# A change to a kernel

A Trainium2 kernel in Tile for eight cores. Each change is traced through the code before it is run; then its result is given, and at the end why.

## The inputs

From the reference program:

~~~python
kernel_name = 'mk_adaln_ffn_d2_seqx_r8_6ee376'
~~~

The reference program's inputs, by name, type and shape, before any split over the cores:

~~~text
x: bfloat16 [32, 128, 128]
fside_BxS_0: bfloat16 [32, 128]
cond_1024: bfloat16 [32, 128]
L0_cond_coeffs: bfloat16 [3, 3, 3]
L0_ffn_Wg: bfloat16 [128, 8]
L0_ffn_bg: bfloat16 [8]
L0_ffn_W1: bfloat16 [8, 128, 256]
L0_ffn_b1: bfloat16 [8, 256]
L0_ffn_W2: bfloat16 [8, 256, 128]
L0_ffn_b2: bfloat16 [8, 128]
L1_cond_Wx: bfloat16 [128, 128]
L1_cond_Wh: bfloat16 [128, 128]
L1_cond_b: bfloat16 [128]
L1_ffn_ln_scale: bfloat16 [128]
L1_ffn_ln_bias: bfloat16 [128]
L1_ffn_gate_w: bfloat16 [8, 128]
L1_ffn_Wg: bfloat16 [8, 128, 256]
L1_ffn_Wu: bfloat16 [8, 128, 256]
L1_ffn_Wd: bfloat16 [8, 256, 128]
L1_ffn_sWg: bfloat16 [128, 256]
L1_ffn_sWu: bfloat16 [128, 256]
L1_ffn_sWd: bfloat16 [256, 128]
~~~

## The kernel

This version passes the check below.

~~~python
import numpy as np
import ml_dtypes
from concourse import mybir
F32 = mybir.dt.float32
BF = mybir.dt.bfloat16
FP16 = mybir.dt.float16
AF = mybir.ActivationFunctionType
OP = mybir.AluOpType
AX = mybir.AxisListType
E = 8
D = 128
NB = 32
W = 2 * NB
SWEEPS = 5
POOL_E = (4, 5)
def input_shard_spec():
    b = ("core_a", "core_b", "hbm")
    return {
        "x": (b, None, None),
        "fside_BxS_0": (b, None),
        "cond_1024": (b, None),
    }
def _bc(ap, n):
    return ap.unsqueeze(len(ap.shape)).to_broadcast(list(ap.shape) + [n])
def _top2_gates(nc, pool, pre, lg, inv_t, eps, gt, w):
    v = nc.vector
    t3 = lambda n: pool.tile([128, 2, E], F32, name=pre + n)
    t2 = lambda n: pool.tile([128, 2], F32, name=pre + n)
    z, s2, rd = t2("z"), t2("s2"), t2("rd")
    mx, d, th, sel, den, ex, es = (t3(n) for n in "mx d th sel den ex es".split())
    for r in range(2):
        v.max(out=mx[:, r, :], in_=lg[:, r, :])
    yield
    w.tensor_tensor(d[:], lg, _bc(mx[:, :, 0], E), OP.subtract)
    yield
    v.tensor_tensor(sel[:], lg, _bc(mx[:, :, 1], E), OP.is_ge)
    yield
    nc.scalar.activation(th[:], d[:], AF.Tanh, scale=0.5 * inv_t)
    yield
    w.tensor_scalar(den[:], th[:], -1.0, 1.0, OP.mult, OP.add)
    v.reciprocal(den[:], den[:])
    yield
    w.tensor_scalar(ex[:], th[:], 1.0, None, OP.add)
    w.tensor_tensor(ex[:], ex[:], den[:], OP.mult)
    yield
    w.tensor_tensor(es[:], ex[:], sel[:], OP.mult)
    yield
    v.tensor_reduce(z[:], ex[:], AX.X, OP.add)
    v.tensor_reduce(s2[:], es[:], AX.X, OP.add)
    yield
    v.scalar_tensor_tensor(rd[:], z[:], float(eps), s2[:], OP.mult, OP.add)
    v.reciprocal(rd[:], rd[:])
    yield
    w.tensor_tensor(gt, es[:], _bc(rd[:], E), OP.mult)
    yield
def kernel(tc, ins, outs):
    nc = tc.nc
    out = outs[0]
    v, s, pe, g = nc.vector, nc.scalar, nc.tensor, nc.gpsimd
    const_np = np.zeros((128, 140), np.float32)
    const_np[:, :128] = np.eye(128)
    for n in range(4):
        for a in range(3):
            for b in range(3):
                r = n * 9 + a * 3 + b
                const_np[r, 128:132] = (a >= 1, a == 0, a == 2, a != 2)
                const_np[r, 132:136] = (b >= 1, b == 0, b == 2, b != 2)
                const_np[r, 136 + n] = 1
    const_d = nc.inline_tensor(const_np.astype(ml_dtypes.bfloat16), "constbf")
    with tc.sbuf_pool(name="const", bufs=1) as cp, tc.sbuf_pool(name="work", bufs=1) as wp, \
            tc.sbuf_pool(name="rot", bufs=3) as rp, tc.psum_pool(name="ps", bufs=1) as pp:
        def A(shape=(128, 512), dt=F32, name="pA"):
            return pp.tile(list(shape), dt, name=name, tag="A", bufs=5)
        s.preload_act_table(AF.Gelu)
        f, c = ins["fside_BxS_0"], ins["cond_1024"]
        FC = [cp.tile([36, 128], BF, name=f"FC{i}") for i in range(2)]
        nc.sync.dma_start(out=FC[1][:], in_=c[:, :].unsqueeze(1).to_broadcast([4, 9, 128]))
        CT = cp.tile([128, 140], BF, name="CT")
        nc.scalar.dma_start(out=CT[:], in_=const_d[:])
        nc.sync.dma_start(out=FC[0][:], in_=f[:, :].unsqueeze(1).to_broadcast([4, 9, 128]))
        I = CT[:, 0:128]
        mk = CT[0:36, 128:140]
        cf = cp.tile([36, 3], BF, name="cf")
        nc.gpsimd.dma_start(
            out=cf[:], in_=ins["L0_cond_coeffs"][:, :, :].rearrange("a b c -> (a b) c").unsqueeze(0).to_broadcast([4, 9, 3])
        )
        X = []
        for h in range(2):
            xt = cp.tile([128, 2, D], BF, name=f"X{h}")
            nc.scalar.dma_start(
                out=xt[:], in_=ins["x"][2 * h:2 * h + 2, :, :].flatten().rearrange("(p r d) -> p r d", p=128, r=2)
            )
            X.append(xt)
        W1 = cp.tile([128, E, 256], BF, name="W1")
        W2 = cp.tile([128, E, 2, D], BF, name="W2")
        w1v = ins["L0_ffn_W1"][:, :, :].rearrange("e d h -> d e h")
        w2v = ins["L0_ffn_W2"][:, :, :].rearrange("e (p c) d -> p e c d", c=2)
        b1r = cp.tile([8, 256], BF, name="b1r")
        b2r = cp.tile([8, D], BF, name="b2r")
        nc.sync.dma_start(out=b1r[:], in_=ins["L0_ffn_b1"][:, :])
        nc.sync.dma_start(out=W1[:, 0:4, :], in_=w1v[:, 0:4, :])
        nc.sync.dma_start(out=W2[:, 0:4], in_=w2v[:, 0:4])
        Wx = cp.tile([128, 128], BF, name="Wx")
        Wh = cp.tile([128, 128], BF, name="Wh")
        nc.sync.dma_start(out=Wx[:], in_=ins["L1_cond_Wx"][:, :])
        nc.sync.dma_start(out=Wh[:], in_=ins["L1_cond_Wh"][:, :])
        nc.sync.dma_start(out=W1[:, 4:8, :], in_=w1v[:, 4:8, :])
        nc.sync.dma_start(out=W2[:, 4:8], in_=w2v[:, 4:8])
        nc.sync.dma_start(out=b2r[:], in_=ins["L0_ffn_b2"][:, :])
        Wg0 = cp.tile([128, E], BF, name="Wg0")
        nc.gpsimd.dma_start(out=Wg0[:], in_=ins["L0_ffn_Wg"][:, :])
        dz = cp.tile([128, 512], BF, name="dz")
        v.memset(dz[:], 0.0)
        bgp = cp.tile([128, 2, E], BF, name="bgp")
        v.memset(bgp[:], 0.0)
        nc.gpsimd.dma_start(out=bgp[0:1, :, :], in_=ins["L0_ffn_bg"][:].unsqueeze(0).to_broadcast([2, E]).unsqueeze(0))
        gwr = cp.tile([8, 128], BF, name="gwr")
        nc.gpsimd.dma_start(out=gwr[:], in_=ins["L1_ffn_gate_w"][:, :])
        lnr = cp.tile([2, 128], BF, name="lnr")
        nc.gpsimd.dma_start(out=lnr[0:1, :], in_=ins["L1_ffn_ln_scale"][:].unsqueeze(0))
        nc.gpsimd.dma_start(out=lnr[1:2, :], in_=ins["L1_ffn_ln_bias"][:].unsqueeze(0))
        bpad = cp.tile([128, 128], BF, name="bpad")
        v.memset(bpad[:], 0.0)
        nc.gpsimd.dma_start(out=bpad[0:1, :], in_=ins["L1_cond_b"][:].unsqueeze(0))
        hc4 = cp.tile([4, 128], BF, name="hc4")
        nc.gpsimd.dma_start(out=hc4[:], in_=c[:, :])
        Wg = cp.tile([128, 9, 256], BF, name="Wg")
        Wu = cp.tile([128, 9, 256], BF, name="Wu")
        Wd = cp.tile([128, 9, 2, D], BF, name="Wd")
        nc.gpsimd.dma_start(out=Wg[:, 8, :], in_=ins["L1_ffn_sWg"][:, :])
        nc.gpsimd.dma_start(out=Wu[:, 8, :], in_=ins["L1_ffn_sWu"][:, :])
        nc.gpsimd.dma_start(out=Wd[:, 8], in_=ins["L1_ffn_sWd"][:, :].rearrange("(p c) d -> p c d", c=2))
        nc.gpsimd.dma_start(out=Wg[:, 0:8, :], in_=ins["L1_ffn_Wg"][:, :, :].rearrange("e d h -> d e h"))
        nc.gpsimd.dma_start(out=Wu[:, 0:8, :], in_=ins["L1_ffn_Wu"][:, :, :].rearrange("e d h -> d e h"))
        nc.gpsimd.dma_start(out=Wd[:, 0:8], in_=ins["L1_ffn_Wd"][:, :, :].rearrange("e (p c) d -> p e c d", c=2))
        e0 = cp.tile([128, 128], BF, name="e0")
        v.memset(e0[:], 0.0)
        v.memset(e0[0:1, :], 1.0)
        ones16 = cp.tile([128, 256], BF, name="ones16")
        v.memset(ones16[:], 1.0)
        one1 = cp.tile([128, 1], FP16, name="one1")
        v.memset(one1[:], 1.0)
        mh = cp.tile([128, 2], F32, name="mh")
        g.memset(mh[:], -0.5)
        m128 = cp.tile([128, 128], F32, name="m128")
        g.memset(m128[:], 1.0 / 128)
        F36 = cp.tile([36, 3, 128], BF, name="F36")
        G36 = cp.tile([36, 2, 256], BF, name="G36")
        b1T = cp.tile([128, 2, 8], F32, name="b1T")
        h0T = cp.tile([128, 4], FP16, name="h0T")
        class Half:
            pass
        a, b = Half(), Half()
        for h, z in enumerate((a, b)):
            z.h = h
            z.xT = cp.tile([128, 256], BF, name=f"xT{h}")
            z.dW = cp.tile([128, 256], BF, name=f"dW{h}")
            z.gt0 = cp.tile([128, 2, E], F32, name=f"gtA{h}")
            z.gt1 = cp.tile([128, 2, E], F32, name=f"gtB{h}")
            z.yT = cp.tile([128, 256], BF, name=f"yT{h}")
            z.xp = cp.tile([128, 256], FP16, name=f"xp{h}")
            z.H = cp.tile([128, 256], FP16, name=f"H{h}")
            z.ends = [cp.tile([128, 2, NB + 1], FP16, name=f"end{h}{i}") for i in range(2)]
            z.mine = cp.tile([128, 2, D], BF, name=f"mine{h}")
            z.oes = {}
        y1 = [wp.tile([36, 128], BF, name=f"y1{i}") for i in range(2)]
        y2 = [wp.tile([36, 128], BF, name=f"y2{i}") for i in range(2)]
        def warm(n):
            wz = A(name="wz")
            for _ in range(n):
                pe.matmul(wz[:], dz[:, 0:128], dz[:], start=True, stop=True)
        def powers():
            mf = wp.tile([36, 12], F32, name="mf")
            v.tensor_copy(mf[:], mk)
            s.activation(y1[0][:], FC[0][:], AF.Identity, scale=mf[:, 0:1], bias=mf[:, 1:2])
            s.activation(y2[0][:], FC[0][:], AF.Identity, scale=mf[:, 2:3], bias=mf[:, 3:4])
            v.tensor_scalar(y1[1][:], FC[1][:], mf[:, 4:5], mf[:, 5:6], OP.mult, OP.add)
            v.tensor_scalar(y2[1][:], FC[1][:], mf[:, 6:7], mf[:, 7:8], OP.mult, OP.add)
            gtab(0)
            gtab(1)
            for i in (2, 1, 0):
                v.scalar_tensor_tensor(F36[:, i, :], y1[0][:], cf[:, i:i + 1], y2[0][:], OP.mult, OP.mult)
        def gtab(n):
            gv = G36[:, n // 2].rearrange("p (c n q) -> p n c q", c=2, n=2)[:, n % 2]
            v.scalar_tensor_tensor(gv, y1[1][:].rearrange("p (q c) -> p c q", c=2), mk[:, 8 + n:9 + n],
                                   y2[1][:].rearrange("p (q c) -> p c q", c=2), OP.mult, OP.mult)
        def transp(z):
            wps = A((128, 256), BF, name="wps")
            for r in range(2):
                pe.transpose(wps[:, r * 128:(r + 1) * 128], X[z.h][:, r, :], I)
            s.copy(z.xT[:], wps[:])
        def cond(z):
            h = z.h
            P01 = pp.tile([128, 2, 256], F32, name="P01", tag="r", bufs=2)
            P2 = A((128, 256), name="P2") if h == 0 else pp.tile([128, 512], F32, name="P2", tag="r", bufs=2)[:, 0:256]
            for i in (2, 1, 0):
                pe.matmul(P2[:] if i == 2 else P01[:, i, :], F36[:, i, :], G36[:, h, :], start=True, stop=True)
            yield
            ta = wp.tile([128, 256], F32, name=f"ta{h}")
            v.tensor_tensor(ta[:], z.xT[:], P2[:], OP.mult)
            yield
            v.tensor_tensor(ta[:], ta[:], P01[:, 1, :], OP.add)
            yield
            v.tensor_tensor(ta[:], ta[:], z.xT[:], OP.mult)
            yield
            v.tensor_tensor(z.dW[:], ta[:], P01[:, 0, :], OP.add)
            yield
        def router0(z):
            h = z.h
            lp = A((128, 2, E), name="lp")
            pe.matmul(lp[:].rearrange("p r e -> p (r e)"), e0[:], bgp[:].rearrange("p r e -> p (r e)"), start=True,
                      stop=False, skip_group_check=True)
            for r in range(2):
                pe.matmul(lp[:, r, :], z.dW[:, r * 128:(r + 1) * 128], Wg0[:], start=False, stop=r == 1,
                          skip_group_check=True)
            lg = wp.tile([128, 2, E], F32, name=f"lg{h}")
            v.tensor_copy(lg[:], lp[:])
            yield
            yield from _top2_gates(nc, wp, f"a{h}", lg[:], 1.0 / 5.0, 1e-9, z.gt0[:], v)
            z.gb = wp.tile([128, 2, E], BF, name=f"gb0{h}")
            v.tensor_copy(z.gb[:], z.gt0[:])
            yield
        def gates_t(z):
            gTp = A((8, 256), name="gTp")
            for r in range(2):
                pe.matmul(gTp[:, r * 128:(r + 1) * 128], z.gb[:, r, :], I, start=True, stop=True)
            z.gT = wp.tile([8, 256], BF, name=f"gT{z.h}")
            v.tensor_copy(z.gT[:], gTp[:])
        def up0(z, e):
            z.u = A((128, 2, 256), name="u")
            z.hh = rp.tile([128, 2, 256], BF, name="h0", tag="h0")
            for cc in range(2):
                pe.matmul(z.u[:, cc, :], W1[:, e, cc::2], z.dW[:], start=True, stop=True)
        def gelu0(z, e, cc):
            s.activation(z.hh[:, cc, :], z.u[:, cc, :], AF.Gelu, bias=b1T[:, cc, e:e + 1])
        def down0(z, e, hh):
            if e % 2 == 0:
                z.oe = A((128, 2, 2, D), name="oe")
                z.oes[e] = z.oe
            for r in range(2):
                for cc in range(2):
                    pe.matmul(z.oe[:, e % 2, r, :], hh[:, cc, r * 128:(r + 1) * 128], W2[:, e, cc, :],
                              start=cc == 0, stop=cc == 1)
        def prod0(z, e, k=None):
            if k != 1:
                z.pr = rp.tile([128, 2, 2, D], BF, name="pr", tag="pr")
            if k is None:
                gv_ = z.gt0[:, :, e:e + 2].rearrange("p r e -> p e r")
                v.tensor_tensor(z.pr[:], z.oes[e][:], _bc(gv_, D), OP.mult)
            else:
                v.tensor_tensor(z.pr[:, k], z.oe[:, k], _bc(z.gt0[:, :, e + k], D), OP.mult)
        def accum0(z, pr, e, ks=(0, 1)):
            for k in ks:
                for r in range(2):
                    pe.matmul(z.yp[:, r * 128:(r + 1) * 128], pr[:, k, r, :], I, start=e + k + r == 0, stop=False,
                              skip_group_check=True)
        def experts0(z):
            z.yp = pp.tile([128, 256], F32, name="yp", tag="acc", bufs=1)
            up0(z, 0)
            cur = (z.u, z.hh)
            yield
            pend, prev = {}, None
            for e in range(E):
                z.u, z.hh = cur
                gelu0(z, e, 0)
                yield
                gelu0(z, e, 1)
                if e + 1 < E:
                    up0(z, e + 1)
                    nxt = (z.u, z.hh)
                if e:
                    down0(z, e - 1, prev)
                if e == 5:
                    gates_t(z)
                    accum0(z, pend.pop(0), 0)
                for p in ({2: (0,), 4: (2,), 6: (4,)}, {4: (0, 2), 6: (4,)})[z.h].get(e, ()):
                    prod0(z, p)
                    pend[p] = z.pr
                if e == 6:
                    accum0(z, pend.pop(2), 2)
                    pe.matmul(z.yp[:], b2r[:], z.gT[:], start=False, stop=False, skip_group_check=True)
                    z.ps = sweep_bank(z, False)
                prev = cur[1]
                cur = nxt
                if e == E - 1:
                    prod0(z, 6, 0)
                    accum0(z, pend.pop(4), 4)
                    z.tail = prev
                yield
        def tail0(z):
            down0(z, E - 1, z.tail)
            prod0(z, 6, 1)
            yield
            accum0(z, z.pr, 6, (0,))
            xp = A((128, 256), name="xp")
            pe.matmul(xp[:], Wx[:], z.xT[:], start=True, stop=False)
            pe.matmul(xp[:], bpad[:], ones16[:], start=False, stop=False)
            yield
            accum0(z, z.pr, 6, (1,))
            v.tensor_copy(z.yT[:], z.yp[:])
            yield
            yv = classes(z.yT)
            for ch in range(2):
                pe.matmul(z.ps[:, 2 * ch:2 * ch + 2], Wx[:], yv[:, ch], start=False, stop=False, skip_group_check=True)
            yield
            pe.matmul(xp[:], Wx[:], z.yT[:], start=False, stop=True)
            v.tensor_scalar(z.xp[:], xp[:], 60000.0, -60000.0, OP.min, OP.max)
            yield
        def classes(tile_):
            return tile_[:].rearrange("p (c n q ch) -> p ch c n q", c=2, n=2, ch=2)
        def step_bank():
            return pp.tile([128, 8, 2, NB], F32, name="step", tag="r", bufs=2)
        def sweep_bank(z, stop, ps=None):
            ps = step_bank() if ps is None else ps
            xv = classes(z.xT)
            for ch in range(2):
                pe.matmul(ps[:, 2 * ch:2 * ch + 2], Wx[:], xv[:, ch], start=ch == 0, stop=False, skip_group_check=True)
            pe.matmul(ps[:, 0:4], bpad[:], ones16[:], start=False, stop=stop, skip_group_check=True)
            return ps
        def cls(ap, k):
            return ap.rearrange("p (c n q ch) -> p c ch n q", c=2, n=2, ch=2)[:, k % 2, k // 2]
        def steps(z, ps, prev, last, end):
            for k in range(4):
                if prev is not None:
                    pe.matmul(ps[:, k], Wh[:], prev, start=False, stop=True, skip_group_check=True)
                if last:
                    dst = cls(z.H[:], k)
                elif k == 3:
                    dst = end[:, :, 1:1 + NB]
                else:
                    st = rp.tile([128, 2, NB], FP16, name="st", tag=f"st{z.h}")
                    dst = st[:]
                s.activation(dst, ps[:, k], AF.Tanh)
                prev = dst
                yield
        def guess(z):
            for i in range(2):
                g.tensor_copy(z.ends[i][:, :, 0:1], h0T[:, 2 * z.h:2 * z.h + 2].unsqueeze(2))
            yield from steps(z, sweep_bank(z, True, A((128, 8, 2, NB), name="gs")), None, False, z.ends[1])
        def rnn(z):
            for w in range(SWEEPS):
                if w == 0:
                    ps = z.ps
                else:
                    ps = step_bank()
                    xv = classes(z.xp)
                    for ch in range(2):
                        pe.matmul(ps[:, 2 * ch:2 * ch + 2], I, xv[:, ch], start=ch == 0, stop=False,
                                  skip_group_check=True)
                yield from steps(z, ps, z.ends[(w + 1) % 2][:, :, 0:NB], w == SWEEPS - 1, z.ends[w % 2])
        def consts1():
            cps = pp.tile([128, 512], F32, name="cps", tag="r", bufs=2)
            gwp, lnp, mean_p, cb_p = cps[:, 0:8], cps[:, 8:10], cps[:, 16:24], cps[:, 24:32]
            pe.matmul(gwp, gwr[:], I[0:8, 0:8], start=True, stop=True)
            pe.matmul(lnp, lnr[:], I[0:2, 0:2], start=True, stop=True)
            gw = cp.tile([128, 8], F32, name="gw")
            v.tensor_copy(gw[:], gwp)
            ln = cp.tile([128, 2], F32, name="ln")
            v.tensor_copy(ln[:], lnp)
            gs = cp.tile([128, 8], F32, name="gs")
            v.tensor_scalar(gs[:], gw[:], ln[:, 0:1], None, OP.mult)
            lnb = cp.tile([128, 128], F32, name="lnb")
            v.tensor_copy(lnb[:], ln[:, 1:2].to_broadcast([128, 128]))
            yield
            pe.matmul(mean_p, m128[:], gs[:], start=True, stop=True)
            pe.matmul(cb_p, lnb[:], gw[:], start=True, stop=True)
            gc = cp.tile([128, 8], F32, name="gc")
            v.tensor_tensor(gc[:], gs[:], mean_p, OP.subtract)
            v.tensor_copy(Rt[:, 0:8], gc[:])
            v.tensor_tensor(Rt[:, 9:17], gc[:], Rt[:, 0:8], OP.subtract)
            v.memset(Rt[:, 8:9], 1.0)
            v.tensor_copy(cb[:], cb_p)
            yield
        Rt = cp.tile([128, 17], BF, name="Rt")
        cb = cp.tile([128, 8], F32, name="cb")
        def router1(z):
            h = z.h
            hsq = wp.tile([128, 256], FP16, name=f"hsq{h}")
            v.tensor_tensor(hsq[:], z.H[:], z.H[:], OP.mult)
            yield
            rl = A((128, 2, 10), name="rl")
            for r in range(2):
                cs = slice(r * 128, (r + 1) * 128)
                pe.matmul(rl[:, r, 0:9], z.H[:, cs], Rt[:, 0:9], start=r == 0, stop=False, skip_group_check=True)
                pe.matmul(rl[:, r, 0:8], z.H[:, cs], Rt[:, 9:17], start=False, stop=False, skip_group_check=True)
                pe.matmul(rl[:, r, 9:10], hsq[:, cs], one1[:], start=False, stop=r == 1, skip_group_check=True)
            yield
            rs = wp.tile([128, 2, 10], F32, name=f"rs{h}")
            s.copy(rs[:], rl[:])
            mu2 = wp.tile([128, 2], F32, name=f"mu2{h}")
            g.tensor_tensor(mu2[:], rs[:, :, 8], rs[:, :, 8], OP.mult)
            g.tensor_scalar(mu2[:], mu2[:], -1.0 / 128, None, OP.mult)
            var = wp.tile([128, 2], F32, name=f"var{h}")
            g.tensor_tensor(var[:], rs[:, :, 9], mu2[:], OP.add)
            g.tensor_scalar(var[:], var[:], 1.0 / 128, 1e-5, OP.mult, OP.add)
            v.tensor_scalar(var[:], var[:], 1e-5, None, OP.max)
            rstd = wp.tile([128, 2], F32, name=f"rstd{h}")
            g.tensor_tensor(rstd[:], var[:], mh[:], OP.pow)
            lg = wp.tile([128, 2, E], F32, name=f"lgb{h}")
            g.tensor_tensor(lg[:], rs[:, :, 0:8], _bc(rstd[:], E), OP.mult)
            g.tensor_tensor(lg[:], lg[:], cb[:].unsqueeze(1).to_broadcast([128, 2, E]), OP.add)
            yield
            yield from _top2_gates(nc, wp, f"b{h}", lg[:], 1.0, 1e-5, z.gt1[:], g)
        ORDERS = [[8] + list(range(8)), list(range(8)) + [8]]
        def g1(z, e):
            z.gp = A((128, 2, 256), name="gp")
            for cc in range(2):
                pe.matmul(z.gp[:, cc, :], Wg[:, e, cc::2], z.H[:], start=True, stop=True)
        def u1(z, e):
            z.up = A((128, 2, 256), name="up")
            for cc in range(2):
                pe.matmul(z.up[:, cc, :], Wu[:, e, cc::2], z.H[:], start=True, stop=True)
        def experts1(z, rt):
            nxt = lambda n: [next(rt, None) for _ in range(n)]
            oe, pend, ts, wait = None, [], {}, []
            ORDER = ORDERS[z.h]
            n = len(ORDER)
            def acc():
                if z.acc is None:
                    z.acc = pp.tile([128, 2, D], F32, name="acc", tag="acc", bufs=1)
                    for r in range(2):
                        pe.matmul(z.acc[:, r, :], z.yT[:, r * 128:(r + 1) * 128], I, start=r == 0, stop=False,
                                  skip_group_check=True)
                return z.acc
            def accum(last):
                p = pend.pop(0)
                accf = acc()[:].rearrange("p r d -> p (r d)")
                for k in range(2):
                    pe.matmul(accf, I, p[:, k].rearrange("p r d -> p (r d)"), start=False, stop=last and k == 1,
                              skip_group_check=True)
            def prods():
                while wait:
                    pe_, po = wait.pop(0)
                    p = rp.tile([128, 2, 2, D], BF, name="pr1", tag="pr")
                    gv_ = z.gt1[:, :, pe_ - 1:pe_ + 1].rearrange("p r e -> p e r")
                    v.tensor_tensor(p[:], po[:], _bc(gv_, D), OP.mult)
                    pend.append(p)
            def down(j):
                nonlocal oe
                e, t = ORDER[j], ts.pop(j)
                if e == 8:
                    for r in range(2):
                        for cc in range(2):
                            pe.matmul(acc()[:, r, :], t[:, cc, r * 128:(r + 1) * 128], Wd[:, e, cc, :],
                                      start=False, stop=j == n - 1 and r + cc == 2, skip_group_check=True)
                    return
                if e % 2 == 0:
                    oe = A((128, 2, 2, D), name="oe1") if z.h == 0 else \
                        pp.tile([128, 2, 2, D], F32, name="oe1", tag="r", bufs=2)
                for r in range(2):
                    for cc in range(2):
                        pe.matmul(oe[:, e % 2, r, :], t[:, cc, r * 128:(r + 1) * 128], Wd[:, e, cc, :],
                                  start=cc == 0, stop=cc == 1)
                if e % 2 == 1:
                    wait.append((e, oe))
            done = 0
            z.acc = None
            next(rt)
            g1(z, ORDER[0])
            yield
            u1(z, ORDER[0])
            next(rt)
            yield
            next(rt)
            for i in range(n):
                e = ORDER[i]
                gp, up = z.gp, z.up
                sg = rp.tile([128, 2, 256], BF, name="sg", tag="sg")
                ts[i] = rp.tile([128, 2, 256], BF, name="t1", tag="t1", bufs=4)
                s.activation(sg[:], gp[:], AF.Silu)
                if i + 1 < n:
                    g1(z, ORDER[i + 1])
                nxt((0, 0, 1, 2, 1)[i] if i < 5 else 0)
                yield
                if e in POOL_E:
                    us = rp.tile([128, 2, 256], BF, name="us", tag="us")
                    s.copy(us[:], up[:])
                    g.tensor_tensor(ts[i][:], sg[:], us[:], OP.mult)
                else:
                    v.tensor_tensor(ts[i][:], sg[:], up[:], OP.mult)
                nxt((0, 0, 2, 1, 9)[i] if i < 5 else 0)
                if len(pend) > 1:
                    accum(False)
                lag = 2 if i and ORDER[i - 1] in POOL_E else 1
                while done <= i - lag:
                    down(done)
                    done += 1
                if i >= 4:
                    prods()
                if i + 1 < n:
                    u1(z, ORDER[i + 1])
                yield
            if ORDER[-1] == 8:
                prods()
                while pend:
                    accum(False)
                while done < n:
                    down(done)
                    done += 1
            else:
                while done < n:
                    down(done)
                    done += 1
                prods()
                yield
                while pend:
                    accum(len(pend) == 1)
            v.tensor_tensor(z.mine[:], z.acc[:], X[z.h][:], OP.add)
            yield
        def ship(z):
            h = z.h
            every = cp.tile([128, 8, 256], BF, name=f"every{h}")
            with tc.collective(replica_groups=[list(range(8))], shared_outs=[every[:]], sems=1) as cc_:
                (recv,) = cc_.sems
                cc_.remote_dma_broadcast_einops(every[:], z.mine[:].rearrange("p r d -> p (r d)"), remote_sem=recv,
                                                repeat="R p f -> S p R f")
                cc_.wait_inc(recv, 16, acquire=[every[:]])
            ov = out[:, :, :].rearrange("(R h n) t d -> h R (n t d)", R=8, h=2)[h].rearrange("R (p f) -> p R f", p=128)
            nc.sync.dma_start(out=ov, in_=every[:])
        def step(gen, n=1):
            ok = True
            for _ in range(n):
                ok = next(gen, 0) is None
            return ok
        def drain(*gens):
            gens = list(gens)
            while gens:
                gens = [q for q in gens if step(q)]
        ET = mybir.EngineType
        with tc.manual_schedule(engines={ET.PE, ET.Activation, ET.DVE}):
            warm(8)
            powers()
            transp(a)
            gtab(2)
            b1p = A((128, 2, 8), name="b1p")
            for cc in range(2):
                pe.matmul(b1p[:, cc, :], b1r[:, cc::2], I[0:8, 0:8], start=True, stop=True)
            transp(b)
            warm(1)
            ca = cond(a)
            step(ca)
            warm(4)
            cb_ = cond(b)
            step(ca, 1)
            gtab(3)
            drain(ca)
            v.tensor_copy(b1T[:], b1p[:])
            l0a, l0b = experts0(a), experts0(b)
            rt = router0(a)
            step(l0a, 2)
            step(rt, 1)
            step(l0a, 2)
            step(cb_)
            step(rt, 3)
            step(l0a, 1)
            step(cb_)
            drain(rt)
            h0p = A((128, 4), name="h0p")
            pe.matmul(h0p[:], hc4[:], I[0:4, 0:4], start=True, stop=True)
            v.tensor_scalar(h0T[:], h0p[:], 60000.0, -60000.0, OP.min, OP.max)
            step(l0a, 2)
            cs = consts1()
            step(cs)
            step(cb_, 1)
            step(l0a, 1)
            ga, gb = guess(a), guess(b)
            while step(ga):
                step(l0a)
                step(cb_)
            drain(cb_)
            rtb = router0(b)
            step(l0a, 2)
            step(cs)
            step(l0a, 2)
            step(l0b, 1)
            drain(l0a)
            ta, tb = tail0(a), tail0(b)
            ra, rb = rnn(a), rnn(b)
            step(ta)
            step(l0b, 1)
            step(ta)
            step(l0b, 1)
            step(ta)
            step(rtb, 1)
            step(l0b, 1)
            step(ta)
            step(ra)
            step(ta)
            step(l0b, 1)
            step(rtb, 1)
            step(ra)
            step(l0b, 1)
            step(rtb, 1)
            n = 0
            while step(ra):
                step(rtb, 4)
                if not step(l0b):
                    break
                n += 1
                if n in (2, 4, 5, 7):
                    step(gb)
            s.preload_act_table(AF.Silu)
            while step(tb):
                step(ra)
            while step(ra):
                warm(1)
                step(rb)
            l1a = experts1(a, router1(a))
            while step(l1a):
                if not step(rb):
                    break
            drain(rb)
            l1b = experts1(b, router1(b))
            step(l1b)
            while step(l1a):
                step(l1b, 2)
            step(l1b, 4)
            ship(a)
            drain(l1b)
            ship(b)
~~~

## The check

Each version is built for the chip and then run in the instruction-level simulator with its race detector on. The run must end, and the outputs must be finite and agree with the reference within bounds. A version can fail by a data race, a semaphore race, a deadlock, NaN or inf, wrong values, a read of memory that it has not written, or a refusal by the build. The simulator fills memory that was never written with NaN and refuses most reads of bytes that still belong to an earlier tile. Tile gives a tile its slot at its first write; tiles of one tag take their slots in the order in which the code first writes them, while other ready work may be reordered; a deadlock over slots is found when the kernel is built.

## Change 1, to the kernel above

~~~diff
--- before.py
+++ after.py
@@ -12,6 +12,7 @@
 NB = 32
 W = 2 * NB
 SWEEPS = 5
+TOL = 2.0 ** -9
 POOL_E = (4, 5)
 def input_shard_spec():
     b = ("core_a", "core_b", "hbm")
@@ -348,6 +349,63 @@
                         pe.matmul(ps[:, 2 * ch:2 * ch + 2], I, xv[:, ch], start=ch == 0, stop=False,
                                   skip_group_check=True)
                 yield from steps(z, ps, z.ends[(w + 1) % 2][:, :, 0:NB], w == SWEEPS - 1, z.ends[w % 2])
+        def verify(z):
+            d = wp.tile([128, 2, NB - 1], F32, name=f"vd{z.h}")
+            v.tensor_tensor(d[:], cls(z.H[:], 3)[:, :, 0:NB - 1], z.ends[SWEEPS % 2][:, :, 1:NB], OP.subtract)
+            yield
+            cn = wp.tile([128, 1], F32, name=f"vc{z.h}")
+            v.tensor_reduce(cn[:], d[:].rearrange("p n q -> p (n q)"), AX.X, OP.max, apply_absolute_value=True)
+            v.tensor_scalar(cn[:], cn[:], TOL, None, OP.is_le)
+            yield
+            vp = A((1, 1), name="vp")
+            pe.matmul(vp[:], cn[:], m128[:, 0:1], start=True, stop=True)
+            z.bad = wp.tile([1, 1], mybir.dt.int32, name=f"bad{z.h}")
+            v.tensor_scalar(z.bad[:], vp[:], 1.0, None, OP.is_lt)
+            yield
+        def redo(z):
+            flag = nc.values_load(z.bad[:], min_val=0, max_val=1)
+            B1 = lambda shape, name: pp.tile(shape, F32, name=name, tag="r", bufs=2)
+            with tc.If(flag != 0):
+                st = z.ends[SWEEPS % 2]
+                with tc.For_i(0, NB, 1):
+                    ps = B1([128, 8, 2, NB], "fs")
+                    xv = classes(z.xp)
+                    for ch in range(2):
+                        pe.matmul(ps[:, 2 * ch:2 * ch + 2], I, xv[:, ch], start=ch == 0, stop=False,
+                                  skip_group_check=True)
+                    prev = st[:, :, 0:NB]
+                    for k in range(4):
+                        pe.matmul(ps[:, k], Wh[:], prev, start=False, stop=True, skip_group_check=True)
+                        prev = cls(z.H[:], k)
+                        s.activation(prev, ps[:, k], AF.Tanh)
+                    v.tensor_copy(st[:, :, 1:1 + NB], prev)
+                drain(router1(z, lambda: B1([128, 2, 10], "frl")))
+                sa = wp.tile([128, 2, D], F32, name=f"fa{z.h}")
+                yb = B1([128, 2, D], "fy")
+                for r in range(2):
+                    pe.matmul(yb[:, r, :], z.yT[:, r * 128:(r + 1) * 128], I, start=True, stop=True)
+                v.tensor_tensor(sa[:], yb[:], X[z.h][:], OP.add)
+                fg = wp.tile([128, 2, 256], BF, name=f"fg{z.h}")
+                ft = wp.tile([128, 2, 256], BF, name=f"ft{z.h}")
+                for e in range(9):
+                    gp, up = B1([128, 2, 256], "fgp"), B1([128, 2, 256], "fup")
+                    for cc in range(2):
+                        pe.matmul(gp[:, cc, :], Wg[:, e, cc::2], z.H[:], start=True, stop=True)
+                        pe.matmul(up[:, cc, :], Wu[:, e, cc::2], z.H[:], start=True, stop=True)
+                    s.activation(fg[:], gp[:], AF.Silu)
+                    v.tensor_tensor(ft[:], fg[:], up[:], OP.mult)
+                    po = B1([128, 2, D], "fo")
+                    for r in range(2):
+                        for cc in range(2):
+                            pe.matmul(po[:, r, :], ft[:, cc, r * 128:(r + 1) * 128], Wd[:, e, cc, :],
+                                      start=cc == 0, stop=cc == 1)
+                    for r in range(2):
+                        if e == 8:
+                            v.tensor_tensor(sa[:, r, :], sa[:, r, :], po[:, r, :], OP.add)
+                        else:
+                            v.scalar_tensor_tensor(sa[:, r, :], po[:, r, :], z.gt1[:, r, e:e + 1], sa[:, r, :],
+                                                   OP.mult, OP.add)
+                v.tensor_copy(z.mine[:], sa[:])
         def consts1():
             cps = pp.tile([128, 512], F32, name="cps", tag="r", bufs=2)
             gwp, lnp, mean_p, cb_p = cps[:, 0:8], cps[:, 8:10], cps[:, 16:24], cps[:, 24:32]
@@ -373,12 +431,12 @@
             yield
         Rt = cp.tile([128, 17], BF, name="Rt")
         cb = cp.tile([128, 8], F32, name="cb")
-        def router1(z):
+        def router1(z, bank=None):
             h = z.h
             hsq = wp.tile([128, 256], FP16, name=f"hsq{h}")
             v.tensor_tensor(hsq[:], z.H[:], z.H[:], OP.mult)
             yield
-            rl = A((128, 2, 10), name="rl")
+            rl = A((128, 2, 10), name="rl") if bank is None else bank()
             for r in range(2):
                 cs = slice(r * 128, (r + 1) * 128)
                 pe.matmul(rl[:, r, 0:9], z.H[:, cs], Rt[:, 0:9], start=r == 0, stop=False, skip_group_check=True)
@@ -613,8 +671,12 @@
             l1b = experts1(b, router1(b))
             step(l1b)
             while step(l1a):
-                step(l1b, 2)
-            step(l1b, 4)
+                step(l1b, 1)
+            drain(verify(a))
+            redo(a)
+            step(l1b, 6)
             ship(a)
             drain(l1b)
+            drain(verify(b))
+            redo(b)
             ship(b)
~~~

### Trace

1. Hunks, in order.
 - `TOL = 2.0 ** -9` is a new constant.
 - `verify(z)` adds work tiles `vd`, `vc` and `bad` (int32 [1,1]), and one PSUM tile `vp` of tag A (bufs 5).
 - `redo(z)` adds a register load, a `tc.If`, and in it a `tc.For_i` of 32 trips. It adds PSUM tiles of tag "r" (bufs 2) and work tiles `fa`, `fg`, `ft`. It rewrites `z.H`, `z.ends[1]`, `z.gt1` and `z.mine`.
 - `router1` gains `bank`, so `rl` can come from "r".
 - At the end, `step(l1b, 2)` becomes `step(l1b, 1)`. verify/redo for a comes next, then `step(l1b, 6)` and `ship(a)`. verify/redo for b comes before `ship(b)`.

2. How far is each generator at the new call? `experts0` yields 1 + 8·2 = 17 times. `l0b` gets 6 calls before the `while step(ra)` loop, so call 18 returns False on loop trip 12, with `ra` at 2 + 12 = 14. `tail0` yields 5 times, taking `ra` to 19. The next loop runs `ra` call 20 with `rb` call 1, and call 21 ends it. `l1a` then pairs with `rb` calls 2 to 21; call 21 is False, so `l1a` has made 20 steps. `experts1(a)` yields 2 + 18 + 1 + 1 = 22 times, because its order ends in 7.

3. From there `step(l1b)` is 1, then `l1a` calls 21 and 22 succeed and 23 fails, so `l1b` stands at 3. `z.mine` of a was written on `l1a` call 22, before `redo(a)`. The old code gave 1 + 4 + 4 = 9 steps before `ship(a)`; the new gives 1 + 2 + 6 = 9. The expert work of b is complete after `drain(l1b)` as before.

4. Does `redo(a)` starve on tag "r"? It needs both slots at once: `gp, up = B1(...), B1(...)`. Half b takes "r" for `oe1`, first written in `down(0)`. With order [0..7, 8], `down` first runs when `i - lag >= 0`, so in the second half of i = 1, step 6. At step 3 only the first half of i = 0 has run, so no `oe1` exists. `rb` is drained and its Tanh reads of the sweep banks were emitted. `cps` was consumed on the two `step(cs)` calls. Both slots are free.

5. Inside the If, follow the two slots: `ps` (loop), `rl`, `yb`, then `gp`, `up`, `po` for each e. `rl` is last read by `s.copy(rs...)`, `yb` by the add into `sa`. For e = 0, `gp` and `up` hold both; Silu reads `gp`, the multiply reads `up`, and only then is `po` first written. For e = 1, `gp` takes the other slot and `up` needs that of `po`, whose last readers are the two DVE ops on `sa` already emitted. Trip 8 is the same with plain adds. No wait points forward.

6. For half b, `redo(b)` follows `drain(l1b)`; all its `oe1` tiles were read by `prods`. "r" is free again.

7. Tag A at `vp` for half a: live tiles of b are `up` of expert 0 and `gp` of expert 1. `gp` of expert 0 and `rl` have had their reads emitted, and the last `oe1` of a was read by `prods` on `l1a` call 21. `vp` makes three of five. During calls 21 and 22 the peak is `oe1` of a, `gp`, `up`, `rl`, four. That also closes the new interleaving.

8. Is the comparison aimed at the right buffer? The last sweep has w = 4: prev is `z.ends[(w + 1) % 2]`, ends[1], which w = 3 wrote. `SWEEPS % 2` is 1. Column 1+q of ends is class 3 at q; `[1:NB]` against H class 3 `[0:NB-1]` gives [128, 2, 31] on both sides, written in full by `dst = end[:, :, 1:1 + NB]`.

9. Flag arithmetic: `cn` is 1 or 0; `m128` is 1/128 in F32, written by `g.memset`. The sum of 128 such values is exactly 1.0, so `is_lt` 1.0 gives 0. A single failing partition gives 127/128 and flag 1. The matmul is [128,1] by [128,1] into [1,1] of F32. `v.tensor_scalar(z.bad...)` has one PSUM input and an SBUF output, so the rule that VectorE takes at most one PSUM tensor input, stated on the Trainium skill's "PSUM — Partial Sum Buffer" page, is kept.

10. If the branch is taken, is its result right? 32 sweeps propagate h0 through all 32 blocks. `ps` takes `start=ch == 0`; ch = 1 writes fresh columns of the cleared bank, then each Wh matmul accumulates. In `po`, the start for r = 1 clears the whole bank's bits, yet r = 0 already has its two passes; the same page says bits are cleared, not data. `yb` has two complete single groups. `sa` starts at yT transposed plus X, gains gated experts 0–7 and ungated 8, matching `experts1`. If not taken, `z.mine` keeps the old value. Both give finite, correct output.

11. Do the repeated names `hsq`, `rs`, `mu2`, `var`, `rstd`, `lgb` and the gate tiles collide? All carry h and sit in bufs 1; the first set for that half was last read in `_top2_gates`, already emitted before `l1a` ended. `z.gt1` is one const tile whose old readers are the earlier `prods`. `fg` and `ft` are rewritten per e, and Tile orders those write-after-read pairs.

12. Legality: `scalar_tensor_tensor` has `po` in PSUM, gt1 as an F32 scalar, `sa` in SBUF. GpSimd touches only `rs` and SBUF tiles. All DVE operands start at partition 0. Each new PSUM tile fits 2 KiB (`fs`: 8·2·32·4 = 2048). PSUM stays 5 + 2 + 1 = 8 banks. SBUF growth is a few KiB against roughly 70 KiB used.

13. Are `ship(a)` and the per-core branch in `redo(b)` at odds? `every` for a is touched only by the collective and the outgoing DMA; the branch touches b's tiles. Each core reaches both ships whichever branch it takes. How the builder treats `values_load`, `tc.If` and `tc.For_i` inside `manual_schedule`, or `apply_absolute_value`, is not visible, and the Trainium skill does not say.

14. Weighing: no slot cycle, unwritten read or wrong bank was found. The riskiest new access is the pair of "r" tiles inside the If while b's experts are in flight; it is closed by `step(l1b, 1)`, which leaves b before its first `down`. The remaining risk is a builder refusal of the control flow. Forecast: it should pass.

Verdict before the run: it passes the check (chance of passing: 66 in 100).

### Result

The version passed the check.

## Why change 1 passed

A near version deadlocked:

~~~text
concourse.bass_interp.DeadlockException: Deadlock detected!
Tile fs_1099 (needed by I-1086, BassTileConditionalBlock from kernel.py::368) is waiting for a slot of tag 'r' of pool 'ps' (bufs=2); only 1 of that tag's slots is held (by oe1_1018), but this control-flow block can't start until as many are free as its body uses.
If the tiles on a line above must be live at the same time, raise bufs= for their tag or give some of them another tag.
Core 0, ins I-1306, InstRemoteDMABroadcastHostgenTriggerAnt from kernel.py::573 deadlocked waiting for instruction I-1301, InstTensorCopy from kernel.py::408 to complete in instruction I-1306
[cut]
~~~

From that version to this one:

~~~diff
--- before.py
+++ after.py
@@ -353,13 +353,13 @@
             d = wp.tile([128, 2, NB - 1], F32, name=f"vd{z.h}")
             v.tensor_tensor(d[:], cls(z.H[:], 3)[:, :, 0:NB - 1], z.ends[SWEEPS % 2][:, :, 1:NB], OP.subtract)
-            v.tensor_scalar(d[:], d[:], 0.0, TOL, OP.abs_max, OP.is_le)
             yield
             cn = wp.tile([128, 1], F32, name=f"vc{z.h}")
-            v.tensor_reduce(cn[:], d[:].rearrange("p n q -> p (n q)"), AX.X, OP.add)
+            v.tensor_reduce(cn[:], d[:].rearrange("p n q -> p (n q)"), AX.X, OP.max, apply_absolute_value=True)
+            v.tensor_scalar(cn[:], cn[:], TOL, None, OP.is_le)
             yield
             vp = A((1, 1), name="vp")
             pe.matmul(vp[:], cn[:], m128[:, 0:1], start=True, stop=True)
             z.bad = wp.tile([1, 1], mybir.dt.int32, name=f"bad{z.h}")
-            v.tensor_scalar(z.bad[:], vp[:], 2.0 * (NB - 1), None, OP.not_equal)
+            v.tensor_scalar(z.bad[:], vp[:], 1.0, None, OP.is_lt)
             yield
         def redo(z):
@@ -672,8 +672,8 @@
             step(l1b)
             while step(l1a):
-                step(l1b, 2)
-            step(l1b, 4)
+                step(l1b, 1)
             drain(verify(a))
             redo(a)
+            step(l1b, 6)
             ship(a)
             drain(l1b)
~~~

The easiest break was slot pressure on tag "r" when `redo(a)` starts while b's experts are in flight. The message states the rule: a control-flow block "can't start until as many are free as its body uses". The body uses both slots of "r", since `gp, up = B1([128, 2, 256], "fgp"), B1([128, 2, 256], "fup")` are live together.

Here `step(l1b)` and two trips of `step(l1b, 1)` put b at call 3. Its first `oe1`, on "r" for b, is written by `down(0)` only in call 6, so both slots are free. `step(l1b, 6)` comes after the block.

The near version ran 1 + 4 + 4 = 9 calls of `l1b` before `redo(a)`. The `oe1` for experts 0 and 1 was written from call 6, and its reader `prods()` first runs under `if i >= 4`, in call 12, after the block. The message names that holder, `oe1_1018`. The block waits for the slot, and the multiply that frees it comes after the block in the manually scheduled order. The broadcast's wait on I-1301 is likely only a consequence, the copy into `z.mine` inside the block. The first hunk's verify arithmetic plays no part in that message.

On a chip. No chip run of this version is shown, and a pass in the simulator leaves that open.

The trace in hindsight. The forecast was right, and step 4 decided it: b stands at call 3, `down` first at call 6, both "r" slots free. Step 3's counts hold on recount.

Step 7 is false in one count: "the peak is `oe1` of a, `gp`, `up`, `rl`, four". The last `oe1` of a is read in `l1a` call 21, while b's `up` and `rl` are first written in `l1b` call 2, after it. The peak is three.

Step 13 left open how `values_load`, `tc.If`, `tc.For_i` and `apply_absolute_value` are treated by the builder, and step 14 carried that doubt; the pass settles that they build. Whether the arm of `redo` was taken is not shown by the result, so step 10's taken case stays reasoned from code, not run as far as is shown.

To carry over. When, in a manually scheduled order, a conditional block that uses several slots of a shared tag is placed between steps of interleaved generators, count which tiles of that tag are written but not yet read for the last time at that point; as many slots as the body uses must be free without any reader issued after the block.
